# A change to a kernel

A Trainium2 kernel in raw Bass. Each change is traced through the code before it is run; then its result is given, and at the end why.

## The inputs

The reference program's inputs, by name, type and shape:

~~~text
L0_attn_x: float32 [8, 256, 256]
L0_attn_Wqkv: float32 [256, 768]
L0_attn_bqkv: float32 [768]
L0_attn_Wout: float32 [256, 256]
L0_attn_bout: float32 [256]
L0_attn_slopes: float32 [16]
L0_ffn_gate_w: float32 [64, 256]
L0_ffn_w_gate: float32 [64, 96, 256]
L0_ffn_w_up: float32 [64, 96, 256]
L0_ffn_w_down: float32 [64, 256, 96]
L1_attn_slope_rate: float32 [16, 1, 1]
L1_attn_w_qkv: float32 [6144, 256]
L1_attn_w_gate: float32 [2048, 256]
L1_attn_w_out: float32 [256, 2048]
L1_attn_norm_w: float32 [2048]
L1_ffn_w_gate: float32 [1024, 256]
L1_ffn_w_up: float32 [1024, 256]
L1_ffn_w_down: float32 [256, 1024]
~~~

## The kernel

This version passes the check below. Parts that the changes do not touch are left out, as marked.

~~~python
from contextlib import ExitStack
import numpy as np
import concourse.bass as bass
from concourse import mybir
F32 = mybir.dt.float32
F32R = mybir.dt.float32r
BF16 = mybir.dt.bfloat16
I32 = mybir.dt.int32
U32 = mybir.dt.uint32
ALU = mybir.AluOpType
ACT = mybir.ActivationFunctionType
AX = mybir.AxisListType.X
P = 128
NB, SEQ, D = 8, 256, 256
T = NB * SEQ
TB = SEQ // P
DC = D // P
# ... lines 18 to 20 left out
E, TOPK, FE = 64, 8, 96
CAP = 2 * T * TOPK // E
CT = CAP // P
H1, HD1 = 16, 128
C1 = H1 * HD1
FH = 1024
# ... lines 27 to 33 stand in the diff
W1_PIECES = E // 2
# ... lines 35 to 41 stand in the diff
NCONST = _at
def shape_constants():
    p = np.arange(P)[:, None]
    i = np.arange(SEQ)[None, :]
# ... lines 46 to 52 stand in the diff
    put("ones", 1.0)
    put("parity", np.concatenate([(p // HD0) % 2 == 0, (p // HD0) % 2 == 1], 1))
    put("slot0", np.arange(E)[None, :] * CAP + 1.0)
    return c
class Steps:
    def __init__(self, eng, sem, per, turn):
        self.eng, self.sem, self.per, self.base, self.n = eng, sem, per, turn * per, 0
# ... lines 60 to 62 left out
    def settled(self, alone=None):
        self.eng.wait_ge(self.sem, self.base + self.n)
        if alone is not None:
            self.eng.sem_inc(alone, 1)
# ... lines 67 to 73 stand in the diff
            return ctx.enter_context(nc.sbuf_tensor(name, shape, dt))
        def sem(name):
# ... lines 76 to 82 stand in the diff
        D1 = sb("D1", [P, H1, SEQ])
        W1 = sb("W1", [P, W1_WORDS])
        nrm = sb("nrm", [P, H1])
        SLOT = sb("SLOT", [P, NB, TB * TOPK], I32)
        WGT = sb("WGT", [P, NB, TB * TOPK])
        ones_b = sb("ones_b", [P, P], BF16)
        before_b = sb("before_b", [P, P], BF16)
        sel_b = sb("sel_b", [P, TB, E], BF16)
        seen_b = sb("seen_b", [P, TB, E], BF16)
        bn = sb("bn", [P, TB, 6])
        bn2 = sb("bn2", [P, TB, 6])
        mv = sb("mv", [P, TB, 2])
        mv2 = sb("mv2", [P, TB, 2])
        var = sb("var", [P, TB])
# ... lines 97 to 108 stand in the diff
                n = int(np.prod(shape))
                v = tensor[:, at[0]:at[0] + n]
                at[0] += n
                assert at[0] <= tensor.shape[1], at[0]
                if dt != tensor.dtype:
                    v = v.bitcast(dt)
                if len(shape) > 1:
                    names = "abcd"[:len(shape)]
                    v = v.rearrange(f"p ({' '.join(names)}) -> p {' '.join(names)}",
                                    **{n: s for n, s in zip(names, shape)})
                return v
            return take
        def stage(*tensors):
            with ExitStack() as own:
                takes = [region(own.enter_context(nc.sbuf_tensor(name, [P, words], dt)))
# ... lines 124 to 139 stand in the diff
        GW = take([DC, E])
        bqk = take([4])
# ... lines 142 to 168 left out
        take, take_r = stage(("experts", EXPERT_WORDS, F32), ("experts_r", EXPERT_R_WORDS, F32R))
        WE = DC * 2 * FE
        Wraw = [take([WE + D]) for _ in range(2)]
        Whi, Wlo = ([take_r([WE + D], F32R) for _ in range(2)] for _ in range(2))
        all_ids = take([E, CT], I32)
        idx = [take([CT], I32) for _ in range(2)]
        xg = [take([CT, D]) for _ in range(2)]
        xhi, xlo = ([take_r([DC, CAP], F32R) for _ in range(2)] for _ in range(2))
# ... lines 177 to 204 stand in the diff
        a_sel_steps a_ntop a_exp a_selb a_rank_ps a_pos_steps a_slot_steps a_scat a_tok a_ids a_stored a_x1sum
# ... lines 206 to 212 stand in the diff
        S = {n: sem(n) for n in NAMES}
        b_wgu = [sem(f"b_wgu{i}") for i in range(2)]
        b_wdn = [sem(f"b_wdn{i}") for i in range(2)]
# ... lines 216 to 221 stand in the diff
        NSMALL = 6
        B2 = 2
        FIRST_IDS = 4
        LASTB = NB - 1
        block = ctx.enter_context(nc.Block())
# ... lines 227 to 233 stand in the diff
            sp.dma_start(nrm[:], norm1).then_inc(S["norm_loaded"], 16)
            sp.wait_ge(S["small_loaded"], 16 * NSMALL)
            sp.dma_start(X[:, TB:, :], x[:, TB:, :]).then_inc(S["x_loaded"], 16)
            sp.wait_ge(S["no_id_ready"], 1)
            n = no_id.shape[1]
            tab = slot_ids.rearrange("(a p n) o -> a p (n o)", a=E * CAP // (P * n), p=P)
            for a in range(tab.shape[0]):
                sp.dma_start(tab[a], no_id.bitcast(I32)).then_inc(S["table_filled"], 16)
            def store_xhat(b):
                sp.wait_ge(S["a_xh2"], b + 1)
                sp.dma_start(xhat_rows[bass.ds(b * SEQ, SEQ), :].rearrange("(t p) d -> p t d", p=P),
                             xh2).then_inc(S["a_stored"], 16)
# ... lines 246 to 251 stand in the diff
                    "(e p c) o -> p e (c o)", p=P, c=CT)).then_inc(S[loaded], 16)
            def load_expert(e, s):
                after(sp, "b_wlo", e - 1)
                after(sp, "b_dlo", e - 1)
                sp.dma_start(Wraw[s][:, 0:WE], moe_in[bass.ds(e, 1)].rearrange("a p n -> (a p) n")
                             ).then_inc(b_wgu[s], 16)
                sp.dma_start(Wraw[s][0:FE, WE:], moe_down[bass.ds(e, 1)].rearrange("a f d -> (a f) d")
                             ).then_inc(b_wdn[s], 16)
            def store_expert(e, s):
                sp.wait_ge(S["b_ya"], e + 1)
                sp.wait_ge(S["b_yb"], e + 1)
# ... lines 263 to 270 left out
            sp.wait_ge(S["a_ids"], 16 * NB * TB * TOPK)
# ... lines 272 to 274 left out
            def load_layer1(i):
                n = W1_WORDS // W1_PIECES
                sp.dma_start(W1[:, bass.ds(i * n, n)], w1[:, bass.ds(i * n, n)]).then_inc(S["l1_loaded"], 16)
# ... lines 278 to 287 left out
            for s in range(2):
                sp.wait_ge(b_stored[s], 16 * E // 2)
# ... lines 290 to 296 stand in the diff
            pool.wait_ge(S["a_scat"], b + 1)
            pool.tensor_copy(tok, tokens[:, bass.ds(b * TB, TB)]).then_inc(S["a_tok"], 1)
            pool.wait_ge(S["a_tok"], b + 1)
            pool.sem_inc(S["pool_carrier"], 1)
            for c in range(TB * TOPK):
                pool.indirect_dma_start(
                    slot_ids, bass.IndirectOffsetOnAxis(ap=scat[:, c:c + 1].bitcast(U32), axis=0),
                    tok[:, c // TOPK:c // TOPK + 1], None, bounds_check=E * CAP - 1, oob_is_err=False,
                ).then_inc(S["a_ids"], 16)
        def rsqrt(pool, ready, done, v, r, n):
            pool.wait_ge(S[ready], n)
# ... lines 308 to 313 stand in the diff
            rsqrt(pool, "a_var", "a_rstd", var[:], rstd[:], 1)
            pool.memset(qz, 0.0).then_inc(S["cleared"], 1)
            def turn(b, ahead, back, scatter):
                if back:
# ... lines 318 to 325 left out
            pool.wait_ge(S["small_loaded"], 16 * NSMALL)
            pool.wait_ge(S["table_filled"], 16 * (E * CAP // (P * no_id.shape[1])))
# ... lines 328 to 335 left out
            pool.wait_ge(S["a_stored"], 16 * NB)
            pool.wait_ge(S["a_slot_steps"], NB * SLOT_STEPS)
            def gather(e, s):
                if not isinstance(e, int) or e >= B2:
                    pool.wait_ge(S["b_x_ps"], e - 1)
                    pool.wait_ge(b_rows[s], (e - s) * 32)
                    pool.sem_inc(S["pool_carrier"], 1)
# ... lines 343 to 345 left out
                pool.sem_inc(S["pool_carrier"], 1)
                for c in range(CT):
                    pool.indirect_dma_start(
                        xg[s][:, c, :], None, xhat_rows,
                        bass.IndirectOffsetOnAxis(ap=idx[s][:, c:c + 1].bitcast(U32), axis=0),
                        bounds_check=T - 1, oob_is_err=False).then_inc(b_rows[s], 16)
            pool.wait_ge(S["b_first_ids"], 16)
            pool.wait_ge(S["xg_cleared"], 1)
# ... lines 354 to 362 left out
            def slots_of(b):
                pool.tensor_copy(sidx, SLOT[:, b, :] if isinstance(b, int) else
                                 SLOT[:, bass.ds(b, 1), :].rearrange("p a n -> p (a n)")
# ... lines 366 to 379 stand in the diff
                    rsqrt(pool, "d_var", "d_rms", var2[:], rstd2[:], b)
                    rsqrt(pool, "d_var4", "d_rstd4", var2[:], rstd2[:], b)
                if ahead:
                    pool.wait_ge(S["d_comb_steps"], (b + 1) * COMB_STEPS)
                    slots_of(b + 1)
                for h in range(H1):
                    if ahead and h < TOPK:
# ... lines 387 to 394 stand in the diff
                        pool.wait_ge(S["d_sq"], b * H1 + h + 1)
                        if h > 1:
                            pool.wait_ge(S["d_ssq"], b * (H1 - 1) + h - 1)
                        pool.tensor_tensor(ssq, ssq, sq[h % 2], ALU.add).then_inc(S["d_ssq"], 1)
            dturn(0, True, False)
            with pool.Fori(1, LASTB) as b:
                dturn(b, True, True)
            dturn(LASTB, False, True)
            rsqrt(pool, "d_var", "d_rms", var2[:], rstd2[:], NB)
            rsqrt(pool, "d_var4", "d_rstd4", var2[:], rstd2[:], NB)
        @block.tensor
        def _(pe):
            def transpose4(dst, src):
# ... lines 408 to 414 stand in the diff
                after(pe, "a_pos_steps", (b - 2) * POS_STEPS)
                transpose4(bank[0], xhA).then_inc(S["a_xT_ps"], 1)
            def a_query(b):
                pe.wait_ge(S["a_xT"], b + 1)
                if isinstance(b, int) and b == 0:
                    pe.wait_ge(S["w0_loaded"], 16)
# ... lines 421 to 439 left out
            def a_out(b):
                pe.wait_ge(S["a_oT"], b + 1)
                after(pe, "a_q", NG * (b + 2 if not isinstance(b, int) or b < LASTB else NB))
                if isinstance(b, int) and b == 0:
                    pe.wait_ge(S["w0o_loaded"], 32)
# ... lines 445 to 464 left out
            def a_attend(b, g):
# ... lines 466 to 472 left out
                for hh in range(G0):
                    h = g * G0 + hh
                    col = (hh % 2) * SEQ
                    last = g % 2 == 1 and hh == G0 - 1
# ... lines 477 to 501 left out
            def turn(b, front, ahead, back):
# ... lines 503 to 520 left out
                if back:
                    a_logits(b - 1)
                if front:
# ... lines 524 to 527 left out
                if back:
# ... lines 529 to 535 stand in the diff
            a_value(0)
# ... lines 537 to 539 left out
            turn(0, True, True, False)
            turn(1, True, True, True)
            with pe.Fori(2, LASTB) as b:
                turn(b, True, True, True)
            turn(LASTB, True, False, True)
            turn(NB, False, False, True)
            pe.wait_ge(S["a_pos_steps"], NB * POS_STEPS)
            def b_trans(e, s):
                pe.wait_ge(b_rows[s], (e - s) * 32 + 64)
# ... lines 549 to 555 stand in the diff
                pe.wait_ge(S["b_xlo"], 2 * e + 2)
                after(pe, "b_h", e - 1)
                for w in range(2):
                    n = 0
                    for c in range(DC):
                        at = (c * 2 + w) * FE
                        for W, x_ in ((Whi, xhi), (Whi, xlo), (Wlo, xhi)):
                            ins = pe.matmul(bank[2 + 2 * s + w][0:FE, :], W[s][:, at:at + FE], x_[s][:, c, :],
# ... lines 564 to 587 left out
            with pe.Fori(1, E // B2 - 1) as i:
# ... lines 589 to 594 left out
            pe.wait_ge(S["w1o_scaled"], 1)
# ... lines 596 to 606 stand in the diff
                for n in range(8):
# ... lines 608 to 632 stand in the diff
                qk = qkD[h % 2]
# ... lines 634 to 636 left out
            def d_attend(b, h):
                pe.wait_ge(S["d_p"], b * H1 + h + 1)
                pe.wait_ge(S["d_g"], b * H1 + h + 1)
                Ph = PD[h % 2]
# ... lines 641 to 645 left out
            def d_project_out(b, h):
# ... lines 647 to 653 left out
                ins.then_inc(S["d_y_ps"], 1)
# ... lines 655 to 679 stand in the diff
                        if t == 0:
                            pe.wait_ge(S["d_h"], b * HJ + j + 1)
                        ins = pe.matmul(bank[5][:, t * D:(t + 1) * D], hF[:, j, t * P:(t + 1) * P],
                                        WFd[:, j, :], start=(j == 0), stop=(j == HJ - 1))
                ins.then_inc(S["d_dn_ps"], 1)
            def dturn(b, front, back):
                if front:
                    d_trans3(b)
                    d_values(b)
                if back:
                    d_trans4(b - 1)
                    d_ffn(b - 1)
                if front:
                    if back:
                        after(pe, "d_out", b)
                    d_project(b, 0)
                    for h in range(H1):
                        d_scores(b, h)
                        if h + 1 < H1:
                            d_project(b, h + 1)
                        d_attend(b, h)
                        if h:
                            d_project_out(b, h - 1)
                    d_project_out(b, H1 - 1)
                    d_square_sums(b)
# ... lines 705 to 710 left out
        def _(act):
            act.dma_start(slope[:, 0:H0], slopes0.partition_broadcast(P)).then_inc(S["small_loaded"], 16)
            act.dma_start(slope[:, H0:], slopes1.partition_broadcast(P)).then_inc(S["small_loaded"], 16)
            act.dma_start(bqk, b0qk).then_inc(S["small_loaded"], 16)
            act.dma_start(bv, b0v.partition_broadcast(P)).then_inc(S["small_loaded"], 16)
            act.dma_start(bo, b0out.partition_broadcast(P)).then_inc(S["small_loaded"], 16)
            act.dma_start(tokens[:], ids).then_inc(S["small_loaded"], 16)
            act.wait_ge(S["consts_loaded"], 16)
            act.wait_ge(S["nslope_ready"], 1)
# ... lines 720 to 726 left out
            def copy(dst, src, ready, n, done):
                act.wait_ge(S[ready], n)
                nc.scalar.activation(dst, src, ACT.Copy).then_inc(S[done], 1)
            def split(a, n=DC):
                return a.rearrange("p (a b) -> p a b", a=n)
# ... lines 732 to 766 left out
            def turn(b, front, ahead, back):
# ... lines 768 to 792 left out
            act.wait_ge(S["a_slot_steps"], NB * SLOT_STEPS)
            act.wait_ge(S["a_stored"], 16 * NB)
            act.wait_ge(S["a_ids"], 16 * NB * TB * TOPK)
            def b_copy(e, s):
                after(act, "b_gu_ps", 2 * e - 2)
                act.wait_ge(S["b_x_ps"], e + 1)
                for c in range(DC):
                    nc.scalar.activation(xhi[s][:, c, :], bank[c][:, :], ACT.Copy).then_inc(S["b_xhi"], 1)
            def b_gate_up(e, s):
                act.wait_ge(b_wgu[s], (e - s) * 8 + 16)
                after(act, "b_gu_ps", 2 * e - 2)
                nc.scalar.activation(Whi[s][:, 0:WE], Wraw[s][:, 0:WE], ACT.Copy).then_inc(S["b_whi"], 1)
            def b_down(e, s):
                act.wait_ge(b_wdn[s], (e - s) * 8 + 16)
                after(act, "b_y_ps", 2 * e - 2)
                nc.scalar.activation(Whi[s][0:FE, WE:], Wraw[s][0:FE, WE:], ACT.Copy).then_inc(S["b_dhi"], 1)
# ... lines 809 to 836 left out
            with act.Fori(1, E // B2 - 1) as i:
# ... lines 838 to 841 left out
            b_result(E - 1, 1)
# ... lines 843 to 865 stand in the diff
                                     ACT.Silu).then_inc(S["d_qk"], 1)
# ... lines 867 to 872 stand in the diff
                elif h > 1:
# ... lines 874 to 877 left out
                nc.scalar.activation(ssq if h == 0 else sq[h % 2], bank[5 + h % 2][:, SEQ:2 * SEQ],
# ... lines 879 to 897 stand in the diff
            nc.vector.memset(vz, 0.0).then_inc(S["cleared_v"], 1)
            nc.vector.memset(seen_b[:], 0.0)
            def decay(dst, ready, done):
                for g in range(4):
                    hs = slice(4 * g, 4 * g + 4)
                    dve.wait_ge(S[ready], g + 1)
                    ins = nc.vector.tensor_tensor(dst[:, hs, :], dst[:, hs, :],
                                                  causal.unsqueeze(1).broadcast_to([P, 4, SEQ]), ALU.mult)
                ins.then_inc(S[done], 1)
            def variances(src, bn_, mv_, var_, steps_sem, per, turn, var_done):
                st = Steps(dve, S[steps_sem], per, turn)
# ... lines 909 to 916 left out
            def scale_rows(src, dst, mv_, rstd_, turn, rstd_done, free, done):
                for name, n in free:
                    after(dve, name, n)
                dve.wait_ge(S[rstd_done], turn + 1)
# ... lines 921 to 924 left out
            def normalize(src, dst, bn_, mv_, var_, rstd_, steps_sem, per, turn, var_done, rstd_done, free, done):
                variances(src, bn_, mv_, var_, steps_sem, per, turn, var_done)
# ... lines 927 to 934 left out
            def a_vals(b, m):
# ... lines 936 to 938 left out
                for t in range(TB):
                    dst = vz[:, t, m * n:(m + 1) * n, :].rearrange("p a b -> p (a b)")
                    dst = bass.AP(dst.tensor, dst.offset, [dst.ap[0], [P + HD0, n], [1, HD0]])
# ... lines 942 to 970 left out
            def a_select(b):
# ... lines 972 to 976 left out
                dve.sem_inc(S["dve_carrier"], 1)
# ... lines 978 to 1042 left out
            def turn(b, stats, front, ahead, back, back2):
# ... lines 1044 to 1072 left out
            dve.wait_ge(S["x_first"], 16)
            a_stats(0)
            a_norm(0)
            dve.wait_ge(S["small_loaded"], 16 * NSMALL)
            nc.vector.tensor_scalar(nslope[:], slope[:], -1.0, None, ALU.mult).then_inc(S["nslope_ready"], 1)
            dve.wait_ge(S["consts_loaded"], 16)
# ... lines 1079 to 1082 left out
            nc.vector.tensor_copy(ones_b[:], ones).then_inc(S["bf_ready"], 1)
            nc.vector.tensor_copy(before_b[:], const("before")).then_inc(S["bf_ready"], 1)
# ... lines 1085 to 1087 left out
            dve.wait_ge(S["x_loaded"], 16)
# ... lines 1089 to 1100 left out
            dve.wait_ge(S["a_ids"], 16 * NB * TB * TOPK)
            dve.wait_ge(S["a_stored"], 16 * NB)
            def b_copy(e, s):
                after(dve, "b_gu_ps", 2 * e - 2)
                for c in range(DC):
                    dve.wait_ge(S["b_xhi"], 2 * e + c + 1)
                    nc.vector.tensor_tensor(xlo[s][:, c, :], bank[c][:, :], xhi[s][:, c, :].bitcast(F32),
                                            ALU.subtract).then_inc(S["b_xlo"], 1)
            def b_gate_up(e, s):
                dve.wait_ge(S["b_whi"], e + 1)
                after(dve, "b_gu_ps", 2 * e - 2)
                nc.vector.tensor_tensor(Wlo[s][:, 0:WE], Wraw[s][:, 0:WE], Whi[s][:, 0:WE].bitcast(F32),
                                        ALU.subtract).then_inc(S["b_wlo"], 1)
            def b_down(e, s):
                dve.wait_ge(S["b_dhi"], e + 1)
                after(dve, "b_y_ps", 2 * e - 2)
                nc.vector.tensor_tensor(Wlo[s][0:FE, WE:], Wraw[s][0:FE, WE:], Whi[s][0:FE, WE:].bitcast(F32),
                                        ALU.subtract).then_inc(S["b_dlo"], 1)
# ... lines 1119 to 1123 left out
            def b_rest(e, s):
                dve.wait_ge(S["b_hhi"], e + 1)
                after(dve, "b_y_ps", 2 * e - 2)
                nc.vector.tensor_tensor(hlo[s][0:FE, :], hB[s][0:FE, :], hhi[s][0:FE, :].bitcast(F32),
                                        ALU.subtract).then_inc(S["b_hlo"], 1)
# ... lines 1129 to 1145 left out
            ins.then_inc(S["xg_cleared"], 1)
# ... lines 1147 to 1154 left out
            with dve.Fori(1, E // B2 - 1) as i:
# ... lines 1156 to 1158 left out
            b_result(E - 2, 0)
            b_result(E - 1, 1)
# ... lines 1161 to 1167 stand in the diff
            ins.then_inc(S["w1o_scaled"], 1)
            def d_combine(b, k):
                for t in range(TB):
                    c = t * TOPK + k
                    dve.wait_ge(d_row[c], b * 16 + 16)
                if k:
                    dve.wait_ge(S["d_comb_steps"], b * COMB_STEPS + TB * k)
# ... lines 1175 to 1181 stand in the diff
                after(dve, "d_comb_steps", b * COMB_STEPS)
                nc.vector.tensor_scalar(wcur[:], WGT[:, b, :] if isinstance(b, int) else
                                        WGT[:, bass.ds(b, 1), :].rearrange("p a n -> p (a n)"),
                                        1.0, None, ALU.mult).then_inc(S["d_wcur"], 1)
                dve.wait_ge(S["d_wcur"], b + 1)
            def d_norm3(b):
                dve.wait_ge(S["d_comb_steps"], (b + 1) * COMB_STEPS)
# ... lines 1189 to 1192 left out
            def d_mask(b, h):
# ... lines 1194 to 1196 left out
                nc.vector.tensor_tensor(PD[h % 2][:, 0:2, :].rearrange("p a b -> p (a b)"), s[:, 0:SEQ],
                                        D1[:, h, :], ALU.mult)
                nc.vector.tensor_tensor(PD[h % 2][:, 2, :], s[:, SEQ:SEQ + P], D1[:, h, 0:P],
                                        ALU.mult).then_inc(S["d_p"], 1)
            def d_gate(b, h):
                dve.wait_ge(S["d_sq"], b * H1 + h + 1)
                after(dve, "d_y_ps", b * H1 + h - 1)
                nc.vector.scalar_tensor_tensor(out=goD[h % 2], in0=gD[h % 2], scalar=1.0,
                                               in1=bank[5 + h % 2][:, SEQ:2 * SEQ], op0=ALU.add,
                                               op1=ALU.mult).then_inc(S["d_go"], 1)
            def d_residual(b):
                dve.wait_ge(S["d_ssq_ps"], b + 1)
# ... lines 1209 to 1214 stand in the diff
                                                         op0=ALU.mult, op1=ALU.add)
                ins.then_inc(S["d_x3"], 1)
# ... lines 1217 to 1238 stand in the diff
                            d_weights(b + 1)
                        if ahead and 2 <= h < 2 + TOPK:
                            d_combine(b + 1, h - 2)
# ... lines 1242 to 1247 stand in the diff
            d_norm3(0)
            dturn(0, True, True, False)
            dturn(1, True, True, True)
            with dve.Fori(2, LASTB) as b:
                dturn(b, True, True, True)
            dturn(LASTB, False, True, True)
            dturn(NB, False, False, True)
# ... lines 1255 to 1257 left out
COMB_STEPS = TB * TOPK
def _chunks(a):
    return np.ascontiguousarray(a.reshape(-1, P, a.shape[1]).transpose(1, 0, 2))
def kernel(**inputs):
    import concourse.bacc as _bacc
# ... lines 1263 to 1270 stand in the diff
    ins = {
        "x": a["L0_attn_x"].reshape(T // P, P, D).transpose(1, 0, 2),
        "consts": shape_constants(),
        "ids": np.arange(T, dtype=np.int32).reshape(T // P, P).T,
        "w0": _chunks(a["L0_attn_Wqkv"]),
        "b0qk": bqkv[:2 * D].reshape(4, P).T,
        "b0v": bqkv[2 * D:],
        "w0out": _chunks(a["L0_attn_Wout"]),
        "b0out": a["L0_attn_bout"],
        "slopes0": a["L0_attn_slopes"],
        "gatew": _chunks(a["L0_ffn_gate_w"].T),
        "moe_in": gu,
# ... lines 1283 to 1292 stand in the diff
    for name, v in ins.items():
        v = np.ascontiguousarray(v)
        arrays[f"in_{name}"] = v
        args.append(nc.dram_tensor(f"in_{name}", v.shape, mybir.dt.from_np(v.dtype), kind="ExternalInput").ap())
    args.append(nc.dram_tensor("out_0", (T, D), F32, kind="ExternalOutput").ap())
    args.append(nc.dram_tensor("xhat_rows", (T, D), F32, kind="Internal").ap())
    args.append(nc.dram_tensor("slot_ids", (E * CAP, 1), I32, kind="Internal").ap())
    args.append(nc.dram_tensor("y_rows", (E * CAP, D), F32, kind="Internal").ap())
# ... lines 1301 to 1303 left out
~~~

## The check

Each version is built for the chip and then run in the instruction-level simulator with its race detector on. The run must end, and the outputs must be finite and agree with the reference within bounds. A version can fail by a data race, a semaphore race, a deadlock, NaN or inf, wrong values, a read of memory that it has not written, or a refusal by the build. The simulator fills memory that was never written with NaN and refuses most reads of bytes that still belong to an earlier tile.

## Change 1, to the kernel above

~~~diff
--- before.py
+++ after.py
@@ -27,7 +27,11 @@
 HJ = FH // P
 EPS_LN, EPS_RMS = 1e-5, 1e-6
 LOWEST = -3.0e38
-STAGE_WORDS = 16500
+VG = C1 // 512
+RING = 4
+STAGE_WORDS = 16900
+LAYER1_WORDS = 11400
+LAYER1_R_WORDS = 4 * DC * 512 + 4 * DC * SEQ
 EXPERT_WORDS = 2 * (DC * 2 * FE + D) + (E + 2) * CT + 4 * CT * D + 2 * CAP
 EXPERT_R_WORDS = 4 * (DC * 2 * FE + D) + 4 * DC * CAP + 4 * CAP
 W1_WORDS = DC * C1 * 4 + H1 * D + 3 * HJ * D
@@ -35,7 +39,7 @@
 DROPPED = 65536.0
 CONSTS = {}
 _at = 0
-for _name, _n in (("ident", P), ("dist", SEQ), ("causal", SEQ), ("before", P), ("ones", P),
+for _name, _n in (("dist", SEQ), ("causal", SEQ), ("before", P), ("ones", P),
                   ("parity", 2), ("slot0", E)):
     CONSTS[_name] = (_at, _at + _n)
     _at += _n
@@ -46,7 +50,6 @@
     c = np.zeros((P, NCONST), np.float32)
     def put(name, a):
         c[:, CONSTS[name][0]:CONSTS[name][1]] = a
-    put("ident", p == np.arange(P)[None, :])
     put("dist", np.maximum(i - p, 0))
     put("causal", i >= p)
     put("before", p < np.arange(P)[None, :])
@@ -67,7 +70,7 @@
     def end(self):
         assert self.n == self.per, (self.n, self.per)
 def build(nc, x, consts, ids, w0, b0qk, b0v, w0out, b0out, slopes0, gatew, moe_in, moe_down,
-          slopes1, w1, norm1, out,
+          slopes1, w1, norm1, identity, out,
           xhat_rows, slot_ids, y_rows):
     with ExitStack() as ctx:
         def sb(name, shape, dt=F32):
@@ -76,7 +79,8 @@
             return ctx.enter_context(nc.semaphore(name))
         bank = [ctx.enter_context(nc.psum_tensor(f"bank{i}", [P, 512], F32)) for i in range(8)]
         X = sb("X", [P, T // P, D])
-        cst = sb("cst", [P, NCONST])
+        ident = sb("ident", [P, P])
+        one = sb("one", [P, 1])
         tokens = sb("tokens", [P, T // P], I32)
         slope = sb("slope", [P, H0 + H1])
         nslope = sb("nslope", [P, H0 + H1])
@@ -97,12 +101,7 @@
         var2 = sb("var2", [P, TB])
         rstd = sb("rstd", [P, TB])
         rstd2 = sb("rstd2", [P, TB])
-        def const(name):
-            a, b = CONSTS[name]
-            return cst[:, a:b]
         half = sb("half", [P, TB])
-        ident, dist, causal = const("ident"), const("dist"), const("causal")
-        parity, slot0, ones = const("parity"), const("slot0"), const("ones")
         def region(tensor):
             at = [0]
             def take(shape, dt=F32):
@@ -124,16 +123,20 @@
                          for name, words, dt in tensors]
             return takes if len(takes) > 1 else takes[0]
         take = region(W1)
-        W1v = take([DC, C1])
-        W1qk = take([DC, H1, 2, HD1])
-        W1g = take([DC, H1, HD1])
+        W1v = take([VG, DC * 512])
+        W1h = take([H1, DC * 3 * HD1])
         W1o = take([H1, D])
-        WF = take([DC, 2, FH])
+        WF = take([HJ, DC * 2 * P])
         WFd = take([HJ, D])
         take = region(W1)
         vz = take([TB, H0, P])
         qz = take([H0, SEQ])
         take = stage(("layer0", STAGE_WORDS, F32))
+        cst = take([NCONST])
+        def const(name):
+            a, b = CONSTS[name]
+            return cst[:, a:b]
+        dist, causal, parity, slot0, ones = (const(n) for n in ("dist", "causal", "parity", "slot0", "ones"))
         D0 = take([H0, SEQ])
         W0 = take([DC, 3 * D])
         W0o = take([DC, D])
@@ -177,28 +180,27 @@
         hB = [take([CAP]) for _ in range(2)]
         hhi, hlo = ([take_r([CAP], F32R) for _ in range(2)] for _ in range(2))
         yo = [take([CT, D]) for _ in range(2)]
-        take = stage(("layer1", STAGE_WORDS, F32))
-        rows = take([TB * TOPK, D])
+        take, take_r = stage(("layer1", LAYER1_WORDS, F32), ("layer1_r", LAYER1_R_WORDS, F32R))
+        rows = take([TB * RING, D])
         sidx = take([TB * TOPK], I32)
         comb = take([TB, D])
         xh3 = take([TB, D])
-        x3T = take([DC, SEQ])
+        Whi1, Wlo1 = ([take_r([DC * 512], F32R) for _ in range(2)] for _ in range(2))
+        x3hi, x3lo, x4hi, x4lo = (take_r([DC, SEQ], F32R) for _ in range(4))
         qkD = [take([2, SEQ]) for _ in range(2)]
         vD = take([TB, C1])
         wcur = take([TB * TOPK])
         PD = [take([3, P]) for _ in range(2)]
+        sgF = [p.rearrange("p a b -> p (a b)")[:, 0:SEQ] for p in PD]
         gD = [take([SEQ]) for _ in range(2)]
         goD = [take([SEQ]) for _ in range(2)]
         sq = [take([SEQ]) for _ in range(2)]
         ssq = take([SEQ])
         x3 = take([TB, D])
         xh4 = xh3
-        x4T = take([DC, SEQ])
-        sgF = [take([SEQ]) for _ in range(2)]
         hF = rows.rearrange("p a b -> p (a b)")[:, 0:HJ * SEQ].rearrange("p (a b) -> p a b", a=HJ)
-        outs = take([TB, D])
         NAMES = """
-        x_first x_loaded consts_loaded small_loaded w0_loaded w0o_loaded norm_loaded table_filled no_id_ready xg_cleared nslope_ready decay0_exp
+        x_first x_loaded ident_loaded consts_loaded small_loaded w0_loaded w0o_loaded norm_loaded table_filled no_id_ready xg_cleared nslope_ready decay0_exp
         decay1_exp decay0_ready decay1_ready setup_dve bf_ready cleared cleared_v half_ready
         a_xhat a_xT_ps a_xT a_q_ps a_k_ps a_v_ps a_q a_k a_v a_sc_ps a_prob a_pv_ps a_oT
         a_out_ps a_x1 a_xh2 a_x2T_ps a_x2T a_log_ps a_logit a_ln_steps a_var a_rstd a_ln2_steps a_var2 a_rstd2
@@ -206,7 +208,7 @@
         b_first_ids b_all_ids b_idx b_x_ps b_xhi b_xlo b_whi b_wlo b_dhi b_dlo
         b_gu_ps b_silu b_h b_hhi b_hlo b_y_ps b_ya b_yb
         l1_loaded w1o_scaled dve_carrier pool_carrier
-        d_sidx d_wcur d_comb_steps d_ln3_steps d_var3 d_rstd3 d_xh3 d_x3T_ps d_x3T d_v_ps d_v
+        d_sidx d_wcur d_comb_steps d_ln3_steps d_var3 d_rstd3 d_xh3 d_x3T_ps d_x3T d_x3lo d_x4lo d_whi d_wlo d_v_ps d_v
         d_qk_ps d_qk d_g_ps d_g d_s_ps d_p d_o_ps d_go d_sq d_ssq d_y_ps d_ssq_ps d_var d_rms d_x3
         d_ln4_steps d_var4 d_rstd4 d_xh4 d_x4T_ps d_x4T d_h_ps d_sg d_h d_dn_ps d_out d_stored
         """.split()
@@ -216,6 +218,26 @@
         b_rows = [sem(f"b_rows{i}") for i in range(2)]
         b_stored = [sem(f"b_stored{i}") for i in range(2)]
         d_row = [sem(f"d_row{i}") for i in range(TB * TOPK)]
+        def row_at(t, k):
+            return t * RING + k % RING
+        V_USE, F_USE, H_USE, USES = 0, VG, VG + HJ, VG + HJ + H1
+        def use_number(turn, i):
+            if isinstance(turn, int) and turn == 0:
+                return i if i < F_USE else i - HJ
+            n = turn * USES + (i - HJ)
+            return n - VG if isinstance(turn, int) and turn == NB else n
+        def uses(front, back):
+            return [i for i in range(USES) if (back if F_USE <= i < H_USE else front)]
+        def two_ahead(turn, i, front, back):
+            now = uses(front, back)
+            last = isinstance(turn, int) and turn >= LASTB
+            line = now + ([] if not front else uses(False, True)[:2] if last else uses(True, True)[:2])
+            k = now.index(i) + 2
+            if k >= len(line):
+                return None
+            return (turn if k < len(now) else turn + 1), line[k]
+        def raw_weights(i):
+            return W1v[:, i, :] if i < F_USE else W1h[:, i - H_USE, :] if i >= H_USE else WF[:, i - F_USE, :]
         def after(eng, name, value):
             if not isinstance(value, int) or value > 0:
                 eng.wait_ge(S[name], value)
@@ -227,7 +249,8 @@
         @block.sync
         def _(sp):
             sp.dma_start(X[:, 0:TB, :], x[:, 0:TB, :]).then_inc(S["x_first"], 16)
-            sp.dma_start(cst[:], consts).then_inc(S["consts_loaded"], 16)
+            sp.dma_start(ident[:], identity).then_inc(S["ident_loaded"], 16)
+            sp.dma_start(cst, consts).then_inc(S["consts_loaded"], 16)
             sp.dma_start(W0, w0).then_inc(S["w0_loaded"], 16)
             sp.dma_start(W0o, w0out).then_inc(S["w0o_loaded"], 16)
             sp.dma_start(GW, gatew).then_inc(S["w0o_loaded"], 16)
@@ -246,6 +269,7 @@
             with sp.Fori(0, NB) as b:
                 store_xhat(b)
             sp.wait_ge(S["a_scat"], NB)
+            sp.wait_ge(S["decay1_ready"], 1)
             sp.wait_ge(S["a_stored"], 16 * NB)
             def load_ids(first, last, loaded):
                 sp.dma_start(all_ids[:, first:last, :], slot_ids[first * CAP:last * CAP, :].rearrange(
@@ -290,7 +314,7 @@
             with sp.Fori(0, NB) as b:
                 sp.wait_ge(S["d_out"], b + 1)
                 sp.dma_start(out[bass.ds(b * SEQ, SEQ), :].rearrange("(t p) d -> p t d", p=P),
-                             outs).then_inc(S["d_stored"], 16)
+                             x3).then_inc(S["d_stored"], 16)
             sp.wait_ge(S["d_stored"], 16 * NB)
         def a_scatter(pool, b):
             after(pool, "a_ids", b * (16 * TB * TOPK))
@@ -308,6 +332,7 @@
             pool.tensor_tensor(r, v, half[:, 0:TB], ALU.pow).then_inc(S[done], 1)
         @block.gpsimd
         def _(pool):
+            pool.memset(one[:], 1.0)
             pool.memset(half[:], -0.5).then_inc(S["half_ready"], 1)
             pool.memset(no_id, 1.0).then_inc(S["no_id_ready"], 1)
             pool.wait_ge(S["half_ready"], 1)
@@ -366,14 +391,20 @@
                                  ).then_inc(S["d_sidx"], 1)
                 pool.wait_ge(S["d_sidx"], b + 1)
                 pool.sem_inc(S["pool_carrier"], 1)
-            def gather_row(c):
+            def gather_rows(b, k):
+                if k >= RING:
+                    pool.wait_ge(S["d_comb_steps"], b * COMB_STEPS + TB * (k - RING + 1))
+                    pool.sem_inc(S["pool_carrier"], 1)
+                for t in range(TB):
+                    gather_row(t * TOPK + k, row_at(t, k))
+            def gather_row(c, at):
                 pool.indirect_dma_start(
-                    rows[:, c, :], None, y_rows,
+                    rows[:, at, :], None, y_rows,
                     bass.IndirectOffsetOnAxis(ap=sidx[:, c:c + 1].bitcast(U32), axis=0),
                     bounds_check=E * CAP - 1, oob_is_err=False).then_inc(d_row[c], 16)
             slots_of(0)
-            for c in range(TB * TOPK):
-                gather_row(c)
+            for k in range(TOPK):
+                gather_rows(0, k)
             rsqrt(pool, "d_var3", "d_rstd3", var[:], rstd[:], 1)
             def dturn(b, ahead, back):
                 if back:
@@ -387,8 +418,7 @@
                         if h == 0 and back:
                             pool.wait_ge(S["d_dn_ps"], b)
                             pool.sem_inc(S["pool_carrier"], 1)
-                        for t in range(TB):
-                            gather_row(t * TOPK + h)
+                        gather_rows(b + 1, h)
                     if ahead and h == 11:
                         rsqrt(pool, "d_var3", "d_rstd3", var[:], rstd[:], b + 2)
                     if h > 0:
@@ -408,7 +438,7 @@
                 for c in range(DC):
                     for t in range(TB):
                         ins = pe.transpose(dst[:, c * SEQ + t * P:c * SEQ + (t + 1) * P],
-                                           src[:, t, c * P:(c + 1) * P], ident)
+                                           src[:, t, c * P:(c + 1) * P], ident[:])
                 return ins
             def a_trans(b):
                 pe.wait_ge(S["a_xhat"], b + 1)
@@ -529,7 +559,7 @@
                     a_rank(b - 1)
                 if front:
                     a_attend(b, 3)
-            pe.wait_ge(S["consts_loaded"], 16)
+            pe.wait_ge(S["ident_loaded"], 16)
             a_trans(0)
             a_query(0)
             a_key(0)
@@ -549,7 +579,7 @@
                 after(pe, "b_xlo", 2 * e)
                 for c in range(DC):
                     for t in range(CT):
-                        ins = pe.transpose(bank[c][:, t * P:(t + 1) * P], xg[s][:, t, c * P:(c + 1) * P], ident)
+                        ins = pe.transpose(bank[c][:, t * P:(t + 1) * P], xg[s][:, t, c * P:(c + 1) * P], ident[:])
                 ins.then_inc(S["b_x_ps"], 1)
             def b_hidden(e, s):
                 pe.wait_ge(S["b_wlo"], e + 1)
@@ -596,11 +626,11 @@
             pe.wait_ge(S["l1_loaded"], 16 * W1_PIECES)
             def d_trans3(b):
                 pe.wait_ge(S["d_xh3"], b + 1)
-                after(pe, "d_x4T", b - 1)
+                after(pe, "d_x4lo", b - 1)
                 after(pe, "d_var", b)
                 transpose4(bank[0], xh3).then_inc(S["d_x3T_ps"], 1)
             def d_values(b):
-                pe.wait_ge(S["d_x3T"], b + 1)
+                pe.wait_ge(S["d_x3lo"], b + 1)
                 after(pe, "d_go", b * H1)
                 after(pe, "d_sq", b * H1)
                 after(pe, "d_out", b - 1)
@@ -608,25 +638,31 @@
                     t, g = n % 2, n // 2
                     if n >= 6:
                         pe.wait_ge(S["d_v"], b * 8 + n - 5)
-                    for c in range(DC):
-                        ins = pe.matmul(bank[1 + n % 6][:, :], x3T[:, c, t * P:(t + 1) * P],
-                                        W1v[:, c, g * 512:(g + 1) * 512], start=(c == 0), stop=(c == DC - 1))
+                    if t == 0:
+                        pe.wait_ge(S["d_wlo"], use_number(b, V_USE + g) + 1)
+                    s = g % 2
+                    for k, (c, x_, W) in enumerate((c, x_, W) for c in range(DC) for x_, W in (
+                            (x3hi, Whi1), (x3hi, Wlo1), (x3lo, Whi1))):
+                        ins = pe.matmul(bank[1 + n % 6][:, :], x_[:, c, t * P:(t + 1) * P],
+                                        W[s][:, c * 512:(c + 1) * 512], start=(k == 0), stop=(k == 3 * DC - 1))
                     ins.then_inc(S["d_v_ps"], 1)
+            def three_passes(out, s, step, at, hi, lo):
+                for k, (c, W, x_) in enumerate((c, W, x_) for c in range(DC) for W, x_ in (
+                        (Whi1, hi), (Whi1, lo), (Wlo1, hi))):
+                    ins = pe.matmul(out, W[s][:, c * step + at:c * step + at + P], x_[:, c, :],
+                                    start=(k == 0), stop=(k == 3 * DC - 1))
+                return ins
             def d_project(b, h):
                 after(pe, "d_qk", b * H1 + h - 1)
                 if h == 0:
                     pe.wait_ge(S["d_v"], b * 8 + 8)
+                pe.wait_ge(S["d_wlo"], use_number(b, H_USE + h) + 1)
                 for w in range(2):
-                    for c in range(DC):
-                        ins = pe.matmul(bank[1 + h % 2][:, w * SEQ:(w + 1) * SEQ], W1qk[:, c, h, w, :],
-                                        x3T[:, c, :], start=(c == 0), stop=(c == DC - 1))
+                    ins = three_passes(bank[1 + h % 2][:, w * SEQ:(w + 1) * SEQ], h % 2, 3 * P, w * P, x3hi, x3lo)
                 ins.then_inc(S["d_qk_ps"], 1)
                 after(pe, "d_sq", b * H1 + h - 1)
                 after(pe, "d_go", b * H1 + h - 1)
-                for c in range(DC):
-                    ins = pe.matmul(bank[5 + h % 2][:, 0:SEQ], W1g[:, c, h, :], x3T[:, c, :],
-                                    start=(c == 0), stop=(c == DC - 1))
-                ins.then_inc(S["d_g_ps"], 1)
+                three_passes(bank[5 + h % 2][:, 0:SEQ], h % 2, 3 * P, 2 * P, x3hi, x3lo).then_inc(S["d_g_ps"], 1)
             def d_scores(b, h):
                 pe.wait_ge(S["d_qk"], b * H1 + h + 1)
                 after(pe, "d_p", b * H1 + h - 1)
@@ -655,25 +691,24 @@
             def d_square_sums(b):
                 pe.wait_ge(S["d_ssq"], (b + 1) * (H1 - 1))
                 for t in range(TB):
-                    ins = pe.matmul(bank[0][:, t:t + 1], ssq[:, t * P:(t + 1) * P], ones[:, 0:1],
+                    ins = pe.matmul(bank[0][:, t:t + 1], ssq[:, t * P:(t + 1) * P], one[:],
                                     start=True, stop=True)
                 ins.then_inc(S["d_ssq_ps"], 1)
             def d_trans4(b):
                 pe.wait_ge(S["d_xh4"], b + 1)
-                after(pe, "d_x3T", b + 2 if not isinstance(b, int) or b < LASTB else NB)
+                after(pe, "d_x3lo", b + 2 if not isinstance(b, int) or b < LASTB else NB)
                 transpose4(bank[0], xh4).then_inc(S["d_x4T_ps"], 1)
             def d_ffn(b):
-                pe.wait_ge(S["d_x4T"], b + 1)
+                pe.wait_ge(S["d_x4lo"], b + 1)
                 for j in range(HJ):
                     if j == 0:
                         after(pe, "d_v", b * 8 + 16 if not isinstance(b, int) or b < LASTB else NB * 8)
                     if j >= 4:
                         pe.wait_ge(S["d_h"], b * HJ + j - 3)
+                    pe.wait_ge(S["d_wlo"], use_number(b + 1, F_USE + j) + 1)
                     for w in range(2):
-                        for c in range(DC):
-                            ins = pe.matmul(bank[1 + j % 4][:, w * SEQ:(w + 1) * SEQ],
-                                            WF[:, c, w, j * P:(j + 1) * P], x4T[:, c, :],
-                                            start=(c == 0), stop=(c == DC - 1))
+                        ins = three_passes(bank[1 + j % 4][:, w * SEQ:(w + 1) * SEQ], j % 2, 2 * P, w * P,
+                                           x4hi, x4lo)
                     ins.then_inc(S["d_h_ps"], 1)
                 for t in range(TB):
                     for j in range(HJ):
@@ -843,23 +878,32 @@
             for s in range(2):
                 act.wait_ge(b_stored[s], 16 * E // 2)
             act.wait_ge(S["b_yb"], E)
-            def d_front(b):
+            def split_weights(turn, i):
+                W = raw_weights(i)
+                nc.scalar.activation(Whi1[i % 2][:, 0:W.shape[1]], W, ACT.Copy).then_inc(S["d_whi"], 1)
+            def refill(turn, i, front, back):
+                if two_ahead(turn, i, front, back):
+                    split_weights(*two_ahead(turn, i, front, back))
+            def d_front(b, back):
                 after(act, "d_y_ps", b * H1)
-                copy(x3T, split(bank[0][:, :]), "d_x3T_ps", b + 1, "d_x3T")
+                copy(x3hi, split(bank[0][:, :]), "d_x3T_ps", b + 1, "d_x3T")
                 for n in range(8):
                     t, g = n % 2, n // 2
                     act.wait_ge(S["d_v_ps"], b * 8 + n + 1)
                     nc.scalar.activation(vD[:, t, g * 512:(g + 1) * 512], bank[1 + n % 6][:, :],
                                          ACT.Silu).then_inc(S["d_v"], 1)
-            def d_back(b):
+                    if t == TB - 1:
+                        refill(b, V_USE + g, True, back)
+            def d_back(b, front):
                 after(act, "d_h_ps", b * HJ)
-                copy(x4T, split(bank[0][:, :]), "d_x4T_ps", b + 1, "d_x4T")
+                copy(x4hi, split(bank[0][:, :]), "d_x4T_ps", b + 1, "d_x4T")
                 for j in range(HJ):
                     act.wait_ge(S["d_h_ps"], b * HJ + j + 1)
                     if j > 1:
                         act.wait_ge(S["d_h"], b * HJ + j - 1)
                     nc.scalar.activation(sgF[j % 2], bank[1 + j % 4][:, 0:SEQ], ACT.Silu).then_inc(S["d_sg"], 1)
-            def d_silu(b, h):
+                    refill(b + 1, F_USE + j, front, True)
+            def d_silu(b, h, back):
                 after(act, "d_s_ps", b * H1 + h - 1)
                 act.wait_ge(S["d_qk_ps"], b * H1 + h + 1)
                 nc.scalar.activation(qkD[h % 2][:, :, :], bank[1 + h % 2][:, :].rearrange("p (a b) -> p a b", a=2),
@@ -867,6 +911,7 @@
                 act.wait_ge(S["d_g_ps"], b * H1 + h + 1)
                 after(act, "d_go", b * H1 + h - 1)
                 nc.scalar.activation(gD[h % 2], bank[5 + h % 2][:, 0:SEQ], ACT.Tanh, scale=0.5).then_inc(S["d_g"], 1)
+                refill(b, H_USE + h, True, back)
             def d_square(b, h):
                 if h == 0:
                     after(act, "d_ssq_ps", b)
@@ -879,19 +924,23 @@
                                      ACT.Square).then_inc(S["d_sq"], 1)
             def dturn(b, front, back):
                 if front:
-                    d_front(b)
-                if back:
-                    d_back(b - 1)
-                if front:
-                    d_silu(b, 0)
+                    d_front(b, back)
+                if back:
+                    d_back(b - 1, front)
+                if front:
+                    d_silu(b, 0, back)
                     for h in range(H1):
                         if h + 1 < H1:
-                            d_silu(b, h + 1)
+                            d_silu(b, h + 1, back)
                         d_square(b, h)
+            act.wait_ge(S["l1_loaded"], 16 * W1_PIECES)
+            for i in range(2):
+                split_weights(0, V_USE + i)
             dturn(0, True, False)
             dturn(1, True, True)
-            with act.Fori(2, NB) as b:
+            with act.Fori(2, LASTB) as b:
                 dturn(b, True, True)
+            dturn(LASTB, True, True)
             dturn(NB, False, True)
         @block.vector
         def _(dve):
@@ -1161,7 +1210,26 @@
             for s in range(2):
                 dve.wait_ge(b_stored[s], 16 * E // 2)
             dve.wait_ge(S["b_ya"], E)
+            def low_part(dst, src, hi):
+                return nc.vector.tensor_tensor(dst, src, hi.bitcast(F32), ALU.subtract)
+            def split_weights(turn, i):
+                W = raw_weights(i)
+                dve.wait_ge(S["d_whi"], use_number(turn, i) + 1)
+                low_part(Wlo1[i % 2][:, 0:W.shape[1]], W, Whi1[i % 2][:, 0:W.shape[1]]).then_inc(S["d_wlo"], 1)
+            def refill(turn, i, front, back):
+                if two_ahead(turn, i, front, back):
+                    split_weights(*two_ahead(turn, i, front, back))
+            def d_low3(b):
+                after(dve, "d_y_ps", b * H1)
+                dve.wait_ge(S["d_x3T"], b + 1)
+                low_part(x3lo, bank[0][:, :].rearrange("p (a b) -> p a b", a=DC), x3hi).then_inc(S["d_x3lo"], 1)
+            def d_low4(b):
+                after(dve, "d_h_ps", b * HJ)
+                dve.wait_ge(S["d_x4T"], b + 1)
+                low_part(x4lo, bank[0][:, :].rearrange("p (a b) -> p a b", a=DC), x4hi).then_inc(S["d_x4lo"], 1)
             dve.wait_ge(S["l1_loaded"], 16 * W1_PIECES)
+            for i in range(2):
+                split_weights(0, V_USE + i)
             dve.wait_ge(S["norm_loaded"], 16)
             for h in range(H1):
                 ins = nc.vector.tensor_scalar(W1o[:, h, :], W1o[:, h, :], nrm[:, h:h + 1], 0.5, ALU.mult, ALU.mult)
@@ -1175,7 +1243,7 @@
                 for t in range(TB):
                     c = t * TOPK + k
                     nc.vector.scalar_tensor_tensor(
-                        out=comb[:, t, :], in0=rows[:, c, :], scalar=wcur[:, c:c + 1],
+                        out=comb[:, t, :], in0=rows[:, row_at(t, k), :], scalar=wcur[:, c:c + 1],
                         in1=xtile(b, t) if k == 0 else comb[:, t, :],
                         op0=ALU.mult, op1=ALU.add).then_inc(S["d_comb_steps"], 1)
             def d_weights(b):
@@ -1209,6 +1277,7 @@
                 nc.vector.tensor_scalar(var2[:], bank[0][:, 0:TB], 1.0 / C1, EPS_RMS, ALU.mult,
                                         ALU.add).then_inc(S["d_var"], 1)
                 dve.wait_ge(S["d_rms"], b + 1)
+                after(dve, "d_stored", b * 16)
                 for t in range(TB):
                     ins = nc.vector.scalar_tensor_tensor(out=x3[:, t, :], in0=bank[7][:, t * D:(t + 1) * D],
                                                          scalar=rstd2[:, t:t + 1], in1=xtile(b, t),
@@ -1217,22 +1286,30 @@
                 dve.wait_ge(S["d_x3"], b + 1)
                 normalize(lambda t: x3[:, t, :], xh4, bn2, mv2, var2, rstd2, "d_ln4_steps", 4, b, "d_var4",
                           "d_rstd4", (("d_x3T_ps", b + 2 if not isinstance(b, int) or b < LASTB else NB),), "d_xh4")
-            def d_ffn(b):
+            def d_ffn(b, front):
                 for j in range(HJ):
                     dve.wait_ge(S["d_sg"], b * HJ + j + 1)
                     if j == 0:
                         after(dve, "d_dn_ps", b)
                     nc.vector.tensor_tensor(hF[:, j, :], sgF[j % 2], bank[1 + j % 4][:, SEQ:2 * SEQ],
                                             ALU.mult).then_inc(S["d_h"], 1)
+                    refill(b + 1, F_USE + j, front, True)
                 dve.wait_ge(S["d_dn_ps"], b + 1)
-                after(dve, "d_stored", b * 16)
-                nc.vector.tensor_tensor(outs, bank[5][:, :].rearrange("p (a b) -> p a b", a=TB), x3,
+                nc.vector.tensor_tensor(x3, bank[5][:, :].rearrange("p (a b) -> p a b", a=TB), x3,
                                         ALU.add).then_inc(S["d_out"], 1)
             def dturn(b, ahead, front, back):
+                if front:
+                    d_low3(b)
                 if back:
                     d_residual(b - 1)
-                    d_ffn(b - 1)
-                if front:
+                if front:
+                    for g in range(VG):
+                        refill(b, V_USE + g, True, back)
+                if back:
+                    d_low4(b - 1)
+                    d_ffn(b - 1, front)
+                if front:
+                    refill(b, H_USE, True, back)
                     for h in range(H1):
                         d_mask(b, h)
                         if ahead and h == 1:
@@ -1242,6 +1319,8 @@
                         if ahead and h == 11:
                             d_norm3(b + 1)
                         d_gate(b, h)
+                        if h + 1 < H1:
+                            refill(b, H_USE + h + 1, True, back)
             d_weights(0)
             for k in range(TOPK):
                 d_combine(0, k)
@@ -1263,8 +1342,11 @@
     from concourse.bass_utils import run_bass_kernel_spmd as _run
     a = {k: np.asarray(v) for k, v in inputs.items()}
     w_qkv = a["L1_attn_w_qkv"].reshape(H1, 3, HD1, D)
-    w_qk = w_qkv[:, :2].transpose(3, 0, 1, 2).reshape(D, -1)
-    w_v = w_qkv[:, 2].reshape(C1, D).T
+    w_v = w_qkv[:, 2].reshape(VG, 512, DC, P).transpose(3, 0, 2, 1)
+    w_head = np.concatenate([w_qkv[:, :2], a["L1_attn_w_gate"].reshape(H1, 1, HD1, D)], 1)
+    w_head = w_head.reshape(H1, 3, HD1, DC, P).transpose(4, 0, 3, 1, 2)
+    w_ffn = np.stack([a["L1_ffn_w_gate"], a["L1_ffn_w_up"]])
+    w_ffn = w_ffn.reshape(2, HJ, P, DC, P).transpose(4, 1, 3, 0, 2)
     bqkv = a["L0_attn_bqkv"]
     gu = np.stack([a["L0_ffn_w_gate"], a["L0_ffn_w_up"]], 1)
     gu = gu.reshape(E, 2, FE, DC, P).transpose(0, 4, 3, 1, 2).reshape(E, P, -1)
@@ -1283,10 +1365,9 @@
         "moe_down": a["L0_ffn_w_down"].transpose(0, 2, 1),
         "slopes1": a["L1_attn_slope_rate"].reshape(H1),
         "w1": np.concatenate([v.reshape(P, -1) for v in (
-            _chunks(w_v), _chunks(w_qk), _chunks(a["L1_attn_w_gate"].T), _chunks(a["L1_attn_w_out"].T),
-            np.stack([_chunks(a["L1_ffn_w_gate"].T), _chunks(a["L1_ffn_w_up"].T)], 2),
-            _chunks(a["L1_ffn_w_down"].T))], 1),
+            w_v, w_head, _chunks(a["L1_attn_w_out"].T), w_ffn, _chunks(a["L1_ffn_w_down"].T))], 1),
         "norm1": a["L1_attn_norm_w"].reshape(H1, P).T,
+        "identity": np.eye(P, dtype=np.float32),
     }
     nc = _bacc.Bacc("TRN2", target_bir_lowering=False, num_devices=1)
     arrays, args = {}, []
~~~

### Trace

1. The hunks in order.
 - Constants: VG=4, RING=4, STAGE_WORDS 16900, LAYER1_WORDS 11400, LAYER1_R_WORDS 6144; `ident` leaves CONSTS.
 - `build` gains `identity`; `ident` and `one` become tensors of their own; `cst` moves into the layer0 stage.
 - The W1 views are regrouped by use (W1v, W1h, WF).
 - The layer1 stage gets an F32R part: Whi1/Wlo1 pairs, x3hi, x3lo, x4hi, x4lo. `rows` shrinks to 8 slots, `sgF` overlays PD, `outs` goes.
 - Semaphores ident_loaded, d_x3lo, d_x4lo, d_whi, d_wlo are added; helpers `use_number`, `uses`, `two_ahead`, `raw_weights` are added.
 - SP: loads identity, waits decay1_ready, stores x3 to out. Pool: memset `one`, ring gathers.
 - PE: three-pass matmuls with d_wlo waits; d_trans3 and d_trans4 wait on d_x4lo and d_x3lo.
 - ACT: high parts and refills, loop split at LASTB. DVE: low parts, refills, a reordered dturn.
 - Host: weights repacked.

2. Does the space fit? Large tensors in words: X 4096, W1 26624, D1 4096, widest stage 11400+6144=17544 (experts: 6664+8704=15368). The sum is 52360. Small ones: ident 128, one 1, tokens 16, slope and nslope 48 with H0=8 (D/HD0, vz's blocks), nrm 16, SLOT and WGT 256, four bf16 tensors 256, statistics about 44: roughly 765. The total is near 53125 words, 212500 bytes, against about 208 KiB, the usable size the Trainium skill gives in its SBUF page. It is close, and allocation padding is not printed. No overflow is shown.

3. Do the layer1 takes fit? 2048+16+512+512+1024+4096+16+768+512+512+512+256+512=11296, under 11400. The F32R part: 4·1024+4·512=6144, exact. hF needs 8·256=2048, all of rows. W1: 4096+12288+4096+4096+2048=26624, equal to W1_WORDS. Layer0's own list is partly left out.

4. Does the numbering of weight uses agree? Turn 0: V gives 0..3, H (i=12..27) gives i−8=4..19. Turn 1 starts at 28−8=20; F i=4 gives 24, H i=12 gives 32, last 47. Turn 2 starts at 48. Turn NB: 224+4−8−4=216, after turn 7's last, 196+19=215. Counts are continuous. Slot parity alternates throughout: 3→12, 27→0, 27→4 each change parity. PE's `g % 2`, `j % 2`, `h % 2` match since F_USE=4 and H_USE=12.

5. May a refill overwrite a slot still being read? ACT refills use k+2 after d_v_ps, d_h_ps or d_g_ps for use k, which PE raises on its last matmul of that use. That matmul came behind d_wlo for use k, so DVE's read of Whi1 is done as well. DVE writes Wlo1 behind d_whi of k+2, which lies behind the same PE increment. The ordering is closed by those waits.

6. Is `two_ahead` right at the seams? Turn 0: `now` is V and H, then V0, V1 of turn 1. Turn LASTB: last is true, so H26, H27 are followed by F0, F1 of turn NB. Turn NB ends with None. ACT's loop was split at LASTB so that this case is an int; DVE's already was.

7. Ring gathers: k≥4 waits d_comb_steps `b * COMB_STEPS + TB * (k - 3)`; for b=0, k=4 that is 2, the two combines of k=0, which held slots 0 and 4. `row_at` gives t·4+k%4 on both sides. For turn 0 DVE's d_combine(0,0) needs only d_row of k=0, so the wait can be met.

8. x3 as the out source: d_residual now has `after(dve, "d_stored", b * 16)` ahead of its x3 write, so SP's store of the earlier batch is finished. `one` is filled by Pool long before layer 1; half_ready comes behind it on Pool, though the explicit chain to PE passes through later Pool steps.

9. Now the order of DVE's dturn. New lines: `if front: d_low3(b)` comes first, then `if back: d_residual(b - 1)`. d_low3 holds `dve.wait_ge(S["d_x3T"], b + 1)`. Who raises d_x3T? ACT's `copy(x3hi, ..., "d_x3T_ps", b + 1, "d_x3T")`. Who raises d_x3T_ps? PE's d_trans3(b), whose waits are d_xh3 ≥ b+1, `after(pe, "d_x4lo", b - 1)` and `after(pe, "d_var", b)`.
 Turn 0: `after` with 0 waits for nothing, the transpose runs, d_low3(0) passes.
 Turn 1: PE d_trans3(1) waits d_var ≥ 1. The increment of d_var is in d_residual: the tensor_scalar that writes var2 from bank[0] ends with `.then_inc(S["d_var"], 1)`. The first call, d_residual(0), stands in DVE's dturn(1) behind d_low3(1).

10. Can d_var reach 1 another way? Turn 0 has back False, so no residual ran. The variances calls carry d_var3 and d_var4, separate names. Pool's `rsqrt(pool, "d_var", "d_rms", ..., b)` in turn b waits on it for count b, agreeing with one increment per batch. So d_var is 0 when DVE enters d_low3(1).
 Could d_x3T be at 2 already? Only ACT's second d_front raises it, behind d_x3T_ps ≥ 2, which needs d_trans3(1).
 The cycle is: DVE at d_x3T ≥ 2, ACT at d_x3T_ps ≥ 2, PE at d_var ≥ 1, and DVE's own later instruction. ACT's d_front(1) cannot skip its wait, and PE cannot pass d_trans3. The PSUM page of the Trainium skill states that VectorE's queue is strict FIFO, so d_residual(0) cannot overtake the blocked wait.

11. Does anything fail earlier? Turn 0 runs through: V0 and V1 are split before it, DVE refills V2, V3, H0, H1 follow ACT's refills, and H refills follow gates. In DVE's head loop the order d_mask, d_gate, refill for h+1 supplies H h+3 while PE needs at most h+2 to let h+1 be gated, so the heads advance.

12. The ring, the numbering and slot reuse close on printed waits. Space is tight but not shown to overflow. The wait of step 9 is unmet on every schedule in turn 1 of layer 1, so the run is expected to stop with DVE, ACT and PE waiting on one another.

Verdict before the run: it deadlocks (chance of passing: 3 in 100).

### Result

The version deadlocked.

~~~text
DeadlockException: Deadlock detected!
simulate(): machine quiescent with 33 timeline(s) still parked — deadlock:
  core 0 I-2505: parked on SemWait { wait: SyncWait { sync_type: semaphore, id: 208, ant_name: Some("d_var"), wait_mode: sem_ge_imm, wait_value: Some(1), wait_reg: None }, receive_overhead_ns: 29 }
  core 0 I-4799: parked on SemWait { wait: SyncWait { sync_type: semaphore, id: 188, ant_name: Some("d_x3T_ps"), wait_mode: sem_ge_imm, wait_value: Some(2), wait_reg: None }, receive_overhead_ns: 8 }
[cut]
~~~

## Trying a fix

Steps 9 and 10 found it: I-2505's `d_var` 1 is PE's wait in `d_trans3(1)`, and I-4799's `d_x3T_ps` 2 is ACT's in `d_front(1)`. The message is cut before DVE's line. `d_residual(b - 1)` must precede `d_low3(b)`.

~~~diff
--- before.py
+++ after.py
@@ -1299,9 +1299,8 @@
                                         ALU.add).then_inc(S["d_out"], 1)
             def dturn(b, ahead, front, back):
+                if back:
+                    d_residual(b - 1)
                 if front:
                     d_low3(b)
-                if back:
-                    d_residual(b - 1)
-                if front:
                     for g in range(VG):
                         refill(b, V_USE + g, True, back)
~~~

`d_residual(0)` now raises `d_var` first, PE's `d_trans3(1)` runs, and its `d_x3T_ps` frees both ACT and the `xh4` write. `d_low3(b)` still precedes the refills and `d_low4`, so `d_values` and `d_trans4` get `d_x3lo`. Counts and space do not change. Turn 1 and later were never reached, so a second fault in the `sgF` overlay, the ring or the weight slots could still show, though their printed waits close. Chance of passing: 86 in 100.

The patched version passed the check.

The run confirms the cure: with `d_residual(b - 1)` ahead of `d_low3(b)` the check passes (not run on a chip). Two corrections. "must precede" is too wide: only the `d_var` increment has to. "Turn 1 and later were never reached" is false: PE and ACT were parked in turn 1. PE's calls of its `dturn` are left out; that I-2505 is PE's wait and not Pool's is inferred from `sem_ge_imm`, since Pool's own wait for `d_var` 1 stands in a `Fori`. Given up: `d_low3(b)` can no longer run before the `d_rms`, `d_stored` and `d_rstd4` waits.

## Why change 1 failed

The deciding rule is the code's semaphore order: a blocked wait on an in-order engine must not stand ahead of an increment that its own producers need. In the passing kernel DVE's turn began with `d_residual`, and no `d_low3` existed. Turn 0 escapes because `after` skips a value of 0. The Trainium skill's PSUM page makes VectorE strict FIFO, so a chip would hang too (not run).

The trace in hindsight. The forecast was right, and steps 9 and 10 decided it.

Step 11 is false in "H refills follow gates". In DVE's `dturn`, `refill(b, H_USE, True, back)` stands before the head loop, so DVE's split for H2 precedes every `d_gate` of that turn; only the later ones follow a `d_gate`. The finding does not depend on it.

The recounts of 52360, 11296, 6144 and 26624 words and of uses 19, 20, 47, 48, 215 and 216 hold. Step 2's `H0=8` is not printed and is probably wrong: `decay` runs over 16 heads, so if the left-out lines call it for `D0`, H0 is 16, `slope` and `nslope` take 64 words, and the total becomes 212564 bytes, still under about 208 KiB. Step 2's open doubt on space is settled as to the build, since the version reached the simulator. Step 8 left the ordering of `one` towards PE open; the patched version passes in the simulator without altering it. No second fault showed.

To carry over. When a new wait is put ahead of old work on an in-order engine, follow its producers back through the other engines and check that none needs an increment which that old work makes; test the first turn in which the skipped zero waits become real.
